# A change to a kernel

A Trainium2 kernel in raw Bass. Each change is traced through the code before it is run; then its result is given, and at the end why.

## The inputs

From the reference program:

~~~python
kernel_name = 'mk_decoder_preln_d1_seqx_r8_440bf5'
~~~

The reference program's inputs, by name, type and shape:

~~~text
x: float32 [32, 64, 512]
ctx_1024: float32 [32, 64, 128]
L0_attn_Wq_d: float32 [512, 12]
L0_attn_bq_d: float32 [12]
L0_attn_W_qk: float32 [12, 128]
L0_attn_b_qk: float32 [128]
L0_attn_Wkv_d: float32 [512, 4]
L0_attn_bkv_d: float32 [4]
L0_attn_Wv_u: float32 [4, 512]
L0_attn_bv_u: float32 [512]
L0_attn_Wo: float32 [512, 512]
L0_attn_bo: float32 [512]
L0_xattn_Wq: float32 [64, 64]
L0_xattn_Wk: float32 [64, 64]
L0_xattn_Wv: float32 [64, 64]
L0_xattn_Wskip: float32 [64, 64]
L0_ffn_lora_A: float32 [8, 16, 512]
L0_ffn_lora_B: float32 [8, 512, 16]
L0_ffn_W: float32 [512, 512]
L0_ffn_bias: float32 [512]
L0_ffn_lora_weights: float32 [8]
~~~

## The kernel

This version passes the check below. Parts that the changes do not touch are left out, as marked.

~~~python
from contextlib import ExitStack
import concourse.bass as bass
from concourse import mybir
F32 = mybir.dt.float32
BF16 = mybir.dt.bfloat16
ALU = mybir.AluOpType
ACT = mybir.ActivationFunctionType
AX_X = mybir.AxisListType.X
P = 128
B, S, D = 32, 64, 512
PAIRS = B * S // P
DC = D // P
H, LAT, QL = 32, 4, 12
HP = H // 2
HD = D // H
CD, CM = S, P
NL, RANK, ALPHA = 8, 16, 32
EPS = 1e-5
# ... lines 19 to 24 stand in the diff
def decoder(nc, io):
    x_d = io["x"].rearrange("b s d -> (b s) d")
    ctx_d = io["ctx_1024"].rearrange("b c m -> (b c) m")
    out_d = io["out"].rearrange("b s d -> (b s) d")
    es = ExitStack()
    with es:
        def sb(name, shape, dt=F32):
# ... lines 32 to 42 stand in the diff
        meanw = sb("meanw", [P, P])
        wqd = sb("wqd", [P, DC, QL])
        w13 = sb("w13", [QL + 1, P])
# ... lines 46 to 55 stand in the diff
        hmask = sb("hmask", [P, DC, H])
        vbd = sb("vbd", [P, DC, H, LAT])
# ... lines 58 to 61 left out
        mout = sb("mout", [P, D])
        cvec = sb("cvec", [P, D])
# ... lines 64 to 73 left out
        lbT = sb("lbT", [P, D])
        lw = sb("lw", [NL, 1])
        spread = sb("spread", [NL, P])
        coef = sb("coef", [P, 1])
        weff = sb("weff", [P, DC, D])
# ... lines 79 to 81 left out
        xin = two("xin", [P, D])
        st1 = sb("st1", [P, 6])
        mv1 = sb("mv1", [P, 2])
        rs1 = sb("rs1", [P, 2])
# ... lines 86 to 98 stand in the diff
        qst = two("qst", [P, H * S], BF16)
        mx0 = two("mx0", [P, 2, HP])
# ... lines 101 to 107 left out
        x1 = sb("x1", [P, D])
        st2 = sb("st2", [P, 6])
        mv2 = two("mv2", [P, 2])
        ve2 = sb("ve2", [P, 1])
        rs2 = two("rs2", [P, 1])
        x1c = two("x1c", [P, D])
        cin = two("cin", [P, CM])
# ... lines 115 to 122 stand in the diff
        pvn = sb("pvn", [P, DC, 2, CD])
        x2T = two("x2T", [P, DC, P])
# ... lines 125 to 128 left out
        x2s = sb("x2s", [P, D])
        x2b = sb("x2b", [P, D])
        y = two("y", [P, D])
        q_scr = [nc.dram_tensor(f"q_scr{u}", (2 * NPART, P, S), BF16, kind="Internal").ap() for u in range(2)]
# ... lines 133 to 142 stand in the diff
        ld_c = [sem(f"s_cin{u}") for u in range(2)]
        q_out = [sem(f"s_qout{u}") for u in range(2)]
        q_in = [sem(f"s_qin{u}") for u in range(2)]
# ... lines 146 to 166 stand in the diff
        @block.sync
        def _(sp):
            sp.dma_start(wqd[:], io["L0_attn_Wq_d"].rearrange("(c p) k -> p c k", p=P)).then_inc(s["ld_attn"], 16)
            sp.dma_start(w13[0:QL, :], io["L0_attn_W_qk"]).then_inc(s["ld_attn"], 16)
# ... lines 171 to 186 stand in the diff
                    sp.dma_start(m_scr[u], mx0T[u][:]).then_inc(m_out[u], 16)
                    sp.wait_ge(m_out[u], nth(n, 1))
                    sp.nop(nofuse=True)
                    for b in range(2):
                        sp.dma_start(qst[u][64 * b + KROWS:64 * b + KALL, :],
                                     m_scr[u].rearrange("(b a h) q -> b a (h q)", b=2, a=NPART)[b]).then_inc(m_in[u], 16)
                def p1_q(n, u):
# ... lines 194 to 200 stand in the diff
                    sp.wait_ge(q_out[u], nth(n, 1))
                    sp.nop(nofuse=True)
                    if has(n, u, 2):
                        sp.wait_ge(s["b0_1"], done(n, u, 2))
                        sp.nop(nofuse=True)
                    for b in range(2):
                        rows = q_scr[u][NPART * b:NPART * (b + 1)].rearrange("a (j h) q -> (a j) (h q)", j=LAT)
# ... lines 208 to 232 stand in the diff
        @block.gpsimd
        def _(pool):
            nc.gpsimd.memset(bq13[:], 1.0).then_inc(s["prep_pool"], 1)
            nc.gpsimd.memset(identf[:], 0.0)
            nc.gpsimd.memset(mhalf[:], -0.5)
# ... lines 238 to 244 stand in the diff
            for u in range(2):
# ... lines 246 to 255 stand in the diff
                                    pattern=[[-1, P]], channel_multiplier=1).then_inc(s["prep_pool"], 1)
# ... lines 257 to 266 stand in the diff
            def rstd(ve, var, out, wait_var, ve_done, rs_done, n, u):
                pool.wait_ge(s[wait_var], done(n, u))
                nc.gpsimd.tensor_tensor(ve, var, epsc[:], ALU.add).then_inc(s[ve_done], 1)
                pool.wait_ge(s[ve_done], done(n, u))
                nc.gpsimd.tensor_tensor(out, ve, mhalf[:], ALU.pow).then_inc(s[rs_done], 1)
            def step(r, n):
                def p1_rstd(n, u):
                    rstd(rs1[:, 1:2], mv1[:, 1:2], rs1[:, 0:1], "mv1", "ve1", "rs1", n, u)
                def p1_residual(n, u):
                    if not has(n, u, 1):
                        pool.wait_ge(s["cvec"], 1)
                    if has(n, u, 2):
                        pool.wait_ge(s["x1"], done(n, u, 2))
# ... lines 280 to 315 stand in the diff
                    nc.gpsimd.tensor_tensor(parts[0], x, one, ALU.mult).then_inc(s[h], 1)
                    pool.wait_ge(s[h], done(n, u))
                    nc.gpsimd.tensor_tensor(rest, x, parts[0], ALU.subtract).then_inc(s[rr], 1)
# ... lines 319 to 322 left out
                def p2_split(n, u):
                    if has(n, u, 1):
                        pool.wait_ge(s["mT0"], done(n, u, 1))
                    split(mx0[u][:], ones[:, 0:2 * HP].rearrange("p (b h) -> p b h", b=2), [mp0[:, :, k, :] for k in range(NPART)], mr0[:],
                          ("mx0_0", "mx0_1"), "mh0", "mm0", "mr0", "ml0", n, u)
                def p3_rstd(n, u):
                    if has(n, u, 2):
                        pool.wait_ge(s["rmat"], done(n, u, 2))
                        pool.wait_ge(s["g"], done(n, u, 2))
# ... lines 332 to 339 stand in the diff
                    rstd(ve3[:], mv3[:, 1:2], rs3[:], "mv3", "ve3", "rs3", n, u)
                def p5_bias(n, u):
                    pool.wait_ge(s["x2s"], done(n, u))
# ... lines 343 to 364 stand in the diff
        @block.scalar
        def _(act):
            act.dma_start(wvu[:], io["L0_attn_Wv_u"]).then_inc(s["ld_vo"], 16)
# ... lines 368 to 379 left out
            act.dma_start(lw[:], io["L0_ffn_lora_weights"].rearrange("(n a) -> n a", a=1)).then_inc(s["ld_ffn"], 16)
            act.dma_start(fbias[:], io["L0_ffn_bias"].rearrange("(a n) -> a n", a=1).broadcast_to([P, D])).then_inc(s["ld_ffn"], 16)
            act.wait_ge(s["wqdT_ps"], 1)
# ... lines 383 to 392 stand in the diff
                nc.scalar.copy(kq[q_, q_], M[2][q_, 0:64])
                nc.scalar.copy(wvbd[q_, q_], M[2][q_, 64:128])
                fin = nc.scalar.copy(wsbd[q_, q_], M[2][q_, 128:192])
            fin.then_inc(s["xw"], 1)
            act.wait_ge(s["mout_ps"], 1)
            nc.scalar.copy(mout[:], M[3][:]).then_inc(s["mout"], 1)
            for k in range(DC):
# ... lines 400 to 420 stand in the diff
                        act.wait_ge(s["b0_1"], done(n, u, 2))
                    nc.scalar.copy(cst[u][:], M[0][:].bitcast(BF16)[:, 0:P]).then_inc(s["cst"], 1)
                def p2_max(n, u):
                    act.wait_ge(s["mT0"], done(n, u))
                    if has(n, u, 2):
                        act.wait_ge(m_out[u], nth(n - 1, 1))
                    nc.scalar.copy(mx0T[u][:], M[1][:].bitcast(BF16)[0:2 * NPART * HP, 0:P]).then_inc(s["mx0T"], 1)
                def p3_exp(n, u, k):
                    act.wait_ge(s[f"b0_{k}"], done(n, u))
                    if has(n, u, 1):
                        act.wait_ge(s["pv0"], done(n, u, 1))
                    nc.scalar.activation(p0[:, k * WIDE:(k + 1) * WIDE], W[k][:], ACT.Exp,
                                         scale=float(LAT) ** -0.5).then_inc(s[f"e0_{k}"], 1)
                def p3_ctx(n, u):
                    act.wait_ge(s["ctxTb"], done(n, u))
                    if has(n, u, 1):
                        act.wait_ge(s["o"], done(n, u, 1))
                    nc.scalar.copy(ctxT[0:64, :], M[1][0:64, 0:P]).then_inc(s["ctx_lo"], 1)
                    nc.scalar.copy(ctxT[64:128, :], M[2][64:128, 0:P]).then_inc(s["ctx_hi"], 1)
# ... lines 440 to 448 left out
                def p4_exp(n, u):
                    act.wait_ge(s["xb"], done(n, u))
                    if has(n, u, 1):
                        act.wait_ge(s["pv1"], done(n, u, 1))
                    nc.scalar.activation(pt[:].rearrange("p b n -> p (b n)"), W[1][:], ACT.Exp,
                                         scale=float(CD) ** -0.5).then_inc(s["e1"], 1)
                def p5_x2(n, u):
                    act.wait_ge(s["x2"], done(n, u))
                    act.wait_ge(s["st3"], done(n, u))
# ... lines 458 to 493 stand in the diff
                ins = nc.vector.tensor_tensor(vbd[:, c], hmask[:, c].unsqueeze(2).broadcast_to([P, H, LAT]),
                                              wvuT[:, c].unsqueeze(1).broadcast_to([P, H, LAT]), ALU.mult)
            ins.then_inc(s["vbd"], 1)
            dve.wait_ge(s["coef"], 1)
            dve.wait_ge(s["lbT_ps"], 1)
            nc.vector.tensor_scalar(lbT[:], W[0][:, 0:D], coef[:], None, ALU.mult).then_inc(s["lbT"], 1)
            dve.wait_ge(s["cvec_ps"], 1)
            nc.vector.tensor_tensor(cvec[:], W[0][:, 512:1024], bo[:], ALU.add).then_inc(s["cvec"], 1)
# ... lines 502 to 504 left out
                nc.vector.tensor_tensor(weff[:, k], M[k % 2][:], weff[:, k], ALU.add).then_inc(s["weff"], 1)
            dve.wait_ge(s["wmean_ps"], 1)
            for k in range(DC):
                nc.vector.tensor_tensor(weff[:, k], weff[:, k], M[2][:], ALU.subtract).then_inc(s["wcen"], 1)
            def step(r, n):
                def p1_norm(n, u):
# ... lines 511 to 514 left out
                    nc.vector.bn_aggr(mv1[:], st1[:]).then_inc(s["mv1"], 1)
                def p1_xn(n, u):
                    dve.wait_ge(s["rs1"], done(n, u))
# ... lines 518 to 523 stand in the diff
                        dve.wait_ge(s["ml0"], done(n, u, 2))
                    nc.vector.tensor_reduce(mx0[u][:, b, :], W[b][:].rearrange("p (h k) -> p h k", k=S), AX_X, ALU.max)\
                        .then_inc(s[f"mx0_{b}"], 1)
                def p3_ctx(n, u):
# ... lines 528 to 535 left out
                def p3_x1(n, u):
                    dve.wait_ge(s["o"], done(n, u))
                    dve.wait_ge(s["x0b"], done(n, u))
                    nc.vector.tensor_tensor(x1[:], M[2][:], x0b[u][:], ALU.add).then_inc(s["x1"], 1)
# ... lines 540 to 550 left out
                    nc.vector.tensor_scalar(x1c[u][:], x1[:], mv2[u][:, 0:1], None, ALU.subtract).then_inc(s["x1c"], 1)
                def p4_max(n, u):
                    dve.wait_ge(s["xa"], done(n, u))
                    if has(n, u, 1):
# ... lines 555 to 560 stand in the diff
                        dve.wait_ge(s["skip"], done(n, u, 1))
                    nc.vector.scalar_tensor_tensor(rmat[:], wsbd[:], rs2[u][:], identf[:], ALU.mult, ALU.add).then_inc(s["rmat"], 1)
                def p4_x2(n, u):
# ... lines 564 to 577 left out
                def p5_stats(n, u):
# ... lines 579 to 585 left out
                def p5_y(n, u):
                    dve.wait_ge(s["ffn"], done(n, u))
                    dve.wait_ge(s["rs3"], done(n, u))
                    dve.wait_ge(s["x2b"], done(n, u))
# ... lines 590 to 617 stand in the diff
            mm = nc.tensor.matmul
            tr = nc.tensor.transpose
            pe.wait_ge(s["prep_pool"], 4)
# ... lines 621 to 625 left out
            pe.wait_ge(s["ld_ffn"], 128)
            for c in range(DC):
                ins = tr(M[1][:, c * LAT:(c + 1) * LAT], wvu[:, c * P:(c + 1) * P], identf[0:LAT, 0:LAT])
# ... lines 629 to 635 stand in the diff
                ins = mm(M[0][:, c * P:(c + 1) * P], wqdT[:, c * P:(c + 1) * P], w13p[0:QL, :], start=True, stop=True)
            ins.then_inc(s["wqc_ps"], 1)
            pe.wait_ge(s["ld_x"], 112)
# ... lines 639 to 665 left out
            ins.then_inc(s["wmean_ps"], 1)
            pe.wait_ge(s["wcen"], DC)
# ... lines 668 to 674 stand in the diff
                    ins.then_inc(s["xT"], 1)
# ... lines 676 to 688 stand in the diff
                        pe.wait_ge(s["pvn" if b == 0 else "e1"], done(n, u, 3))
                    elif has(n, u, 2):
# ... lines 691 to 695 left out
                    rows = slice(64 * b, 64 * b + KROWS)
# ... lines 697 to 700 left out
                def p2_maxT(n, u):
# ... lines 702 to 742 left out
                def p3_out(n, u):
                    pe.wait_ge(s["ctx_lo"], done(n, u))
                    pe.wait_ge(s["ctx_hi"], done(n, u))
                    mm(M[2][:], ctxT[:], mout[:], start=True, stop=True).then_inc(s["o"], 1)
                def p4_gv(n, u):
                    pe.wait_ge(s["x1"], done(n, u))
                    pe.wait_ge(ld_c[u], nth(n, 1))
                    mm(M[2][:, 0:CM], kq[:], cin[u][:], start=True, stop=True)
                    mm(M[2][:, CM:CM + P], cin[u][:], wvbd[:], start=True, stop=True).then_inc(s["gv"], 1)
                def p4_a(n, u):
# ... lines 753 to 758 left out
                    for b in range(2):
                        rows = slice(64 * b, 64 * b + 64)
                        for c in range(DC):
                            col = b * 512 + c * P
                            ins = mm(W[0][:, col:col + P], x1c[u][rows, c * P:(c + 1) * P], g[rows, :], start=True, stop=True)
                    ins.then_inc(s["xa"], 1)
                def p4_b(n, u):
                    if not last(n, u):
                        pe.wait_ge(s["e0_1"], done(n, u, -1))
                    else:
# ... lines 769 to 783 stand in the diff
                    pe.wait_ge(s["rmat"], done(n, u))
                    for c in range(DC):
                        ins = mm(M[3][:, c * P:(c + 1) * P], x1c[u][:, c * P:(c + 1) * P], rmat[:], start=True, stop=True)
                    ins.then_inc(s["skip"], 1)
                def p4_values(n, u):
# ... lines 789 to 791 left out
                    for b in range(2):
                        for c in range(DC):
                            col = b * 512 + c * (CD + 1)
                            ins = mm(W[0][:, col:col + CD + 1], pt[:, b, c * P:(c + 1) * P], v65[u][:, b, :], start=True, stop=True)
                    ins.then_inc(s["pv1"], 1)
                def p5_x2(n, u):
                    pe.wait_ge(s["x2T"], done(n, u))
# ... lines 799 to 843 stand in the diff
        "L0_xattn_Wv", "L0_xattn_Wskip", "L0_ffn_lora_A", "L0_ffn_lora_B", "L0_ffn_W", "L0_ffn_bias",
        "L0_ffn_lora_weights"]
def kernel(**inputs):
# ... lines 847 to 851 left out
    arrays, io = {}, {}
    for name in _INS:
        a = _np.ascontiguousarray(inputs[name])
        arrays[f"in_{name}"] = a
        io[name] = nc.dram_tensor(f"in_{name}", a.shape, _mybir.dt.from_np(a.dtype), kind="ExternalInput").ap()
# ... lines 857 to 860 left out
~~~

## The check

Each version is built for the chip and then run in the instruction-level simulator with its race detector on. The run must end, and the outputs must be finite and agree with the reference within bounds. A version can fail by a data race, a semaphore race, a deadlock, NaN or inf, wrong values, a read of memory that it has not written, or a refusal by the build. The simulator fills memory that was never written with NaN and refuses most reads of bytes that still belong to an earlier tile. The race detector takes semaphore waits and drains, with what follows from them, as order. Queue order serves between TensorE's matmuls and transposes, except in the row-tile case below; on another engine it does not order a compute instruction's write after an earlier compute instruction's read, whatever the distance. It also counts as data races, when nothing orders them, two engines on one PSUM bank and 32-partition quadrant, reads included; two matmuls from different row tiles of one tiling mode into one bank and quadrant; and two Pool instructions in which different Q7 cores both read or both write the same 16 partitions, the cores being counted from each operand's start partition. A wait on an engine's compute instruction covers its earlier compute instructions. Most reads of SBUF or PSUM bytes last written under another tensor's name are refused, padding included.

## Change 1, to the kernel above

~~~diff
--- before.py
+++ after.py
@@ -19,6 +19,7 @@
 NPART = 3
 KROWS = NPART * NPART * LAT
 KALL = KROWS + NPART
+MROWS = DC * 2 * NPART
 WIDE = 2 * 512
 def done(n, u, back=0):
     return 2 * n + (u + 1 - back)
@@ -32,11 +33,14 @@
             return es.enter_context(nc.sbuf_tensor(name, shape, dt))
         def sem(name):
             return es.enter_context(nc.semaphore(name))
+        cmask = sb("cmask", [MROWS, DC, P])
+        bsel4 = sb("bsel4", [MROWS, DC, 2])
+        nsel = sb("nsel", [MROWS, 2])
+        nselb = sb("nselb", [MROWS, 2], BF16)
         identf = sb("identf", [P, P])
         ident = sb("ident", [P, P], BF16)
-        negid = sb("negid", [P, P], BF16)
         half36 = sb("half36", [P, 2, KROWS], BF16)
-        half5 = sb("half5", [P, 2, LAT + 1])
+        half5 = sb("half5", [P, 2, LAT])
         mhalf = sb("mhalf", [P, 1])
         epsc = sb("epsc", [P, 1])
         ones = sb("ones", [P, P])
@@ -46,10 +50,8 @@
         w13p = sb("w13p", [QL + 1, P])
         bq13 = sb("bq13", [QL + 1, 1])
         wqdT = sb("wqdT", [QL, D])
-        wqc = sb("wqc", [P, DC, P])
-        bqc = sb("bqc", [P, 1])
-        wkv = sb("wkv", [P, DC, LAT])
-        bkv = sb("bkv", [P, LAT])
+        wqc = sb("wqc", [P, DC, P + LAT])
+        bqc = sb("bqc", [P, P + LAT])
         wvu = sb("wvu", [LAT, D])
         vT = sb("vT", [P, DC * LAT + DC])
         wvuT = vT[:, 0:DC * LAT].rearrange("p (c j) -> p c j", j=LAT)
@@ -86,13 +88,10 @@
         xn = two("xn", [P, D])
         x0b = two("x0b", [P, D])
         xnT = sb("xnT", [P, DC, P])
-        q32 = sb("q32", [P, P])
-        qr = sb("qr", [P, 2, S])
+        qc = sb("qc", [P, P + LAT])
+        qr = sb("qr", [P, P + LAT])
+        qcp = sb("qcp", [P, NPART, P + LAT], BF16)
         qpart = two("qpart", [P, 2, NPART, S], BF16)
-        c32 = sb("c32", [P, LAT])
-        c5 = sb("c5", [P, LAT + 1])
-        cr = sb("cr", [P, LAT])
-        cs = sb("cs", [P, NPART, NPART, LAT], BF16)
         ctile = two("ctile", [P, 2, S], BF16)
         cbd = two("cbd", [P, 2, LAT + 1])
         cst = two("cst", [P, P], BF16)
@@ -115,8 +114,9 @@
         g = sb("g", [P, CM])
         v65 = two("v65", [P, 2, CD + 1])
         mx1 = sb("mx1", [P, 2, DC])
-        mr1 = sb("mr1", [P, 2, DC])
-        mp1 = sb("mp1", [P, NPART, 2, DC], BF16)
+        mr1 = sb("mr1", [P, DC, 2])
+        mp1 = sb("mp1", [P, DC, 2, NPART], BF16)
+        mexp = sb("mexp", [MROWS, DC, P], BF16)
         pt = sb("pt", [P, 2, D])
         rmat = sb("rmat", [P, P])
         rden1 = sb("rden1", [P, 2, DC])
@@ -133,10 +133,10 @@
         m_scr = [nc.dram_tensor(f"m_scr{u}", (2 * NPART * HP, P), BF16, kind="Internal").ap() for u in range(2)]
         W = [es.enter_context(nc.psum_tensor(f"wide{k}", [P, WIDE], F32)) for k in range(2)]
         M = [es.enter_context(nc.psum_tensor(f"bank{k}", [P, 512], F32)) for k in range(4)]
-        names = """ld_attn ld_vo ld_x ld_ffn prep_pool wqdT_ps wvuT_ps cols_ps wqc_ps xw_ps lbT_ps mout_ps w13p halves cvec_ps wT_ps lora_ps wmean_ps wqdT wvuT coef wqc xw mout wT vbd lbT cvec weff wcen
-        st1 mv1 ve1 rs1 xn xT xnT x0b qc q32 qh c32 qr qm ql c5 ch cr cm cl cbd ctile cstT cst
+        names = """ld_attn ld_vo ld_x ld_ffn prep_pool wqdT_ps wvuT_ps cols_ps wqc_ps xw_ps lbT_ps mout_ps w13p halves bsel4 nsel nselb cvec_ps wT_ps lora_ps wmean_ps wqdT wvuT coef wqc xw mout wT vbd lbT cvec weff wcen
+        st1 mv1 ve1 rs1 xn xT xnT x0b qc_ps qc qh qr qm ql cbd ctile qT qpart cstT cst
         a0_0 a0_1 mx0_0 mx0_1 mh0 mr0 mm0 ml0 mT0 mx0T b0_0 b0_1 e0_0 e0_1 pv0 rden0 ctxn ctxTa ctxTb ctx_lo ctx_hi
-        o x1 st2 mv2 ve2 rs2 x1c gv g v xa mx1 mh1 mr1 mm1 ml1 xb e1 rmat skip pv1 rden1 pvn x2T
+        o x1 st2 mv2 ve2 rs2 x1c gv g v xa mx1 mh1 mr1 mm1 ml1 mT1 mexp xb e1 rmat skip pv1 rden1 pvn x2T
         x2 st3 mv3 ve3 rs3 x2s ffn x2b y"""
         s = {n: sem("s_" + n) for n in names.split()}
         ld_x = [sem(f"s_xin{u}") for u in range(2)]
@@ -146,21 +146,22 @@
         m_out = [sem(f"s_mout{u}") for u in range(2)]
         m_in = [sem(f"s_min{u}") for u in range(2)]
         y_out = [sem(f"s_stored{u}") for u in range(2)]
-        steps = PAIRS + 4
+        PHASES = 6
+        FIRST = PHASES + 2
         def run(eng, step):
             def pairs(i):
-                return [(i - k) // 2 if 0 <= i - k < PAIRS else None for k in range(5)]
-            for i in range(6):
+                return [(i - k) // 2 if 0 <= i - k < PAIRS else None for k in range(PHASES)]
+            for i in range(FIRST):
                 step(i % 2, pairs(i))
-            with eng.Fori(3, PAIRS // 2) as j:
+            with eng.Fori(FIRST // 2, PAIRS // 2) as j:
                 for r in range(2):
-                    step(r, [j + (r - k) // 2 if (r - k) // 2 else j for k in range(5)])
-            for i in range(PAIRS, steps):
+                    step(r, [j + (r - k) // 2 if (r - k) // 2 else j for k in range(PHASES)])
+            for i in range(PAIRS, PAIRS + PHASES - 1):
                 step(i % 2, pairs(i))
         def has(n, u, back):
             return not isinstance(n, int) or 2 * n + u >= back
-        def last(n, u):
-            return isinstance(n, int) and 2 * n + u == PAIRS - 1
+        def last(n, u, ahead=1):
+            return isinstance(n, int) and 2 * n + u + ahead >= PAIRS
         def nth(n, k):
             return n * (16 * k) + 16 * k
         block = es.enter_context(nc.Block())
@@ -171,16 +172,9 @@
             sp.dma_start(w13[QL:QL + 1, :], io["L0_attn_b_qk"].rearrange("(a n) -> a n", a=1)).then_inc(s["ld_attn"], 16)
             sp.wait_ge(s["prep_pool"], 1)
             sp.dma_start(bq13[0:QL, :], io["L0_attn_bq_d"].rearrange("(n a) -> n a", a=1)).then_inc(s["ld_attn"], 16)
-            sp.dma_start(wkv[:], io["L0_attn_Wkv_d"].rearrange("(c p) k -> p c k", p=P)).then_inc(s["ld_attn"], 16)
-            sp.dma_start(bkv[:], io["L0_attn_bkv_d"].rearrange("(a n) -> a n", a=1).broadcast_to([P, LAT])).then_inc(s["ld_attn"], 16)
+            sp.dma_start(wqc[:, :, P:P + LAT], io["L0_attn_Wkv_d"].rearrange("(c p) k -> p c k", p=P)).then_inc(s["ld_attn"], 16)
+            sp.dma_start(bqc[:, P:P + LAT], io["L0_attn_bkv_d"].rearrange("(a n) -> a n", a=1).broadcast_to([P, LAT])).then_inc(s["ld_attn"], 16)
             def step(r, n):
-                def p1_load(n, u):
-                    if has(n, u, 2):
-                        sp.wait_ge(s["xn"], done(n, u, 2))
-                        sp.nop(nofuse=True)
-                        sp.wait_ge(s["x0b"], done(n, u, 2))
-                        sp.nop(nofuse=True)
-                    sp.dma_start(xin[u][:], x_d[bass.ds((n * 2 + u) * P, P), :]).then_inc(ld_x[u], 16)
                 def p2_max(n, u):
                     sp.wait_ge(s["mx0T"], done(n, u))
                     sp.nop(nofuse=True)
@@ -194,7 +188,7 @@
                     if has(n, u, 2):
                         sp.wait_ge(q_in[u], nth(n - 1, 6))
                         sp.nop(nofuse=True)
-                    sp.wait_ge(s["ql"], done(n, u))
+                    sp.wait_ge(s["qpart"], done(n, u))
                     sp.nop(nofuse=True)
                     sp.dma_start(q_scr[u].rearrange("k p q -> p k q"),
                                  qpart[u][:].rearrange("p b a q -> p (b a) q")).then_inc(q_out[u], 16)
@@ -208,25 +202,16 @@
                         for part in range(NPART):
                             r0 = 64 * b + part * NPART * LAT
                             sp.dma_start(qst[u][r0:r0 + NPART * LAT, :], rows).then_inc(q_in[u], 16)
-                def p4_load(n, u):
-                    if has(n, u, 2):
-                        sp.wait_ge(s["gv"], done(n, u, 2))
-                        sp.nop(nofuse=True)
-                    sp.dma_start(cin[u][:], ctx_d[bass.ds((n * 2 + u) * P, P), :]).then_inc(ld_c[u], 16)
                 def p5_store(n, u):
                     sp.wait_ge(s["y"], done(n, u))
                     sp.nop(nofuse=True)
                     sp.dma_start(out_d[bass.ds((n * 2 + u) * P, P), :], y[u][:]).then_inc(y_out[u], 16)
-                if n[0] is not None:
-                    p1_load(n[0], r)
                 if n[2] is not None:
-                    p4_load(n[2], r)
+                    p2_max(n[2], r)
                 if n[1] is not None:
-                    p2_max(n[1], 1 - r)
-                if n[0] is not None:
-                    p1_q(n[0], r)
-                if n[4] is not None:
-                    p5_store(n[4], r)
+                    p1_q(n[1], 1 - r)
+                if n[5] is not None:
+                    p5_store(n[5], 1 - r)
             run(sp, step)
             for u in range(2):
                 sp.wait_ge(y_out[u], nth(PAIRS // 2 - 1, 1))
@@ -238,7 +223,6 @@
             nc.gpsimd.memset(epsc[:], EPS)
             nc.gpsimd.memset(ones[:], 1.0)
             nc.gpsimd.memset(meanw[:], 1.0 / D)
-            nc.gpsimd.memset(c5[:], 1.0)
             for t_ in (half36, half5, kq, wvbd, wsbd):
                 nc.gpsimd.memset(t_[:], 0.0)
             nc.gpsimd.memset(spread[:], 1.0)
@@ -246,10 +230,17 @@
                 nc.gpsimd.memset(ctile[u][:], 0.0)
                 nc.gpsimd.memset(qst[u][:], 0.0)
                 nc.gpsimd.memset(v65[u][:], 1.0)
+                nc.gpsimd.memset(cbd[u][:], 0.0)
+            nc.gpsimd.memset(cmask[:], 1.0)
+            nc.gpsimd.memset(bsel4[:], 1.0)
             nc.gpsimd.memset(hmask[:], 1.0).then_inc(s["prep_pool"], 1)
             pool.wait_ge(s["prep_pool"], 2)
             nc.gpsimd.affine_select(out=hmask[:], in_=hmask[:], compare_op=ALU.is_ge, fill=0.0, base=0,
                                     pattern=[[P, DC], [-HD, 2], [-2 * HD, HP]], channel_multiplier=1)
+            nc.gpsimd.affine_select(out=cmask[:], in_=cmask[:], compare_op=ALU.is_ge, fill=0.0, base=0,
+                                    pattern=[[-2 * NPART, DC], [0, P]], channel_multiplier=1)
+            nc.gpsimd.affine_select(out=bsel4[:], in_=bsel4[:], compare_op=ALU.is_ge, fill=0.0, base=0,
+                                    pattern=[[-2 * NPART, DC], [-NPART, 2]], channel_multiplier=1)
             nc.gpsimd.affine_select(out=spread[:], in_=spread[:], compare_op=ALU.is_ge, fill=0.0, base=0,
                                     pattern=[[1, P]], channel_multiplier=-RANK)
             nc.gpsimd.affine_select(out=identf[:], in_=identf[:], compare_op=ALU.not_equal, fill=1.0, base=0,
@@ -257,10 +248,13 @@
             pool.wait_ge(s["prep_pool"], 3)
             nc.gpsimd.affine_select(out=hmask[:], in_=hmask[:], compare_op=ALU.is_ge, fill=0.0, base=HD - 1,
                                     pattern=[[-P, DC], [HD, 2], [2 * HD, HP]], channel_multiplier=-1)
+            nc.gpsimd.affine_select(out=cmask[:], in_=cmask[:], compare_op=ALU.is_ge, fill=0.0, base=2 * NPART - 1,
+                                    pattern=[[2 * NPART, DC], [0, P]], channel_multiplier=-1)
+            nc.gpsimd.affine_select(out=bsel4[:], in_=bsel4[:], compare_op=ALU.is_ge, fill=0.0, base=NPART - 1,
+                                    pattern=[[2 * NPART, DC], [NPART, 2]], channel_multiplier=-1).then_inc(s["bsel4"], 1)
             nc.gpsimd.affine_select(out=spread[:], in_=spread[:], compare_op=ALU.is_ge, fill=0.0, base=RANK - 1,
                                     pattern=[[-1, P]], channel_multiplier=RANK)
-            nc.gpsimd.tensor_copy(ident[:], identf[:])
-            nc.gpsimd.tensor_scalar(negid[:], identf[:], -1.0, 0.0, ALU.mult, ALU.add).then_inc(s["prep_pool"], 1)
+            nc.gpsimd.tensor_copy(ident[:], identf[:]).then_inc(s["prep_pool"], 1)
             pool.wait_ge(s["ld_attn"], 96)
             nc.gpsimd.tensor_copy(w13p[:].rearrange("c (j h) -> c j h", j=LAT),
                                   w13[:].rearrange("c (h j) -> c j h", j=LAT)).then_inc(s["w13p"], 1)
@@ -280,36 +274,28 @@
                     pool.wait_ge(ld_x[u], nth(n, 1))
                     nc.gpsimd.tensor_tensor(x0b[u][:], xin[u][:], cvec[:], ALU.add).then_inc(s["x0b"], 1)
                 def p1_q(n, u):
+                    one = ones[:, 0:1].broadcast_to([P, P + LAT])
                     pool.wait_ge(s["qh"], done(n, u))
-                    nc.gpsimd.tensor_tensor(qr[:], q32[:].rearrange("p (b q) -> p b q", b=2), qpart[u][:, :, 0, :], ALU.subtract).then_inc(s["qr"], 1)
+                    if has(n, u, 1):
+                        pool.wait_ge(s["qT"], done(n, u, 1))
+                    nc.gpsimd.tensor_tensor(qr[:], qc[:], qcp[:, 0, :], ALU.subtract).then_inc(s["qr"], 1)
+                    if has(n, u, 2):
+                        pool.wait_ge(s["pv0"], done(n, u, 2))
+                    nc.gpsimd.tensor_tensor(cbd[u][:, :, 0:LAT], qc[:, P:P + LAT].unsqueeze(1).broadcast_to([P, 2, LAT]),
+                                            half5[:], ALU.mult).then_inc(s["cbd"], 1)
                     pool.wait_ge(s["qr"], done(n, u))
-                    nc.gpsimd.tensor_tensor(qpart[u][:, :, 1, :], qr[:], ones[:].rearrange("p (b q) -> p b q", b=2), ALU.mult).then_inc(s["qm"], 1)
+                    nc.gpsimd.tensor_tensor(qcp[:, 1, :], qr[:], one, ALU.mult).then_inc(s["qm"], 1)
                     pool.wait_ge(s["qm"], done(n, u))
-                    nc.gpsimd.tensor_tensor(qpart[u][:, :, 2, :], qr[:], qpart[u][:, :, 1, :], ALU.subtract).then_inc(s["ql"], 1)
-                def p1_c(n, u):
-                    pool.wait_ge(s["c32"], done(n, u))
-                    nc.gpsimd.tensor_tensor(c5[:, 0:LAT], c32[:], bkv[:], ALU.add).then_inc(s["c5"], 1)
-                    pool.wait_ge(s["c5"], done(n, u))
-                    c_all = c5[:, 0:LAT].unsqueeze(1).broadcast_to([P, NPART, LAT])
-                    r_all = cr[:].unsqueeze(1).broadcast_to([P, NPART, LAT])
-                    ones12 = ones[:, 0:NPART * LAT].rearrange("p (a j) -> p a j", j=LAT)
-                    nc.gpsimd.tensor_tensor(cs[:, 0], c_all, ones12, ALU.mult).then_inc(s["ch"], 1)
-                    if has(n, u, 2):
-                        pool.wait_ge(s["pv0"], done(n, u, 2))
-                    nc.gpsimd.tensor_tensor(cbd[u][:], c5[:].unsqueeze(1).broadcast_to([P, 2, LAT + 1]),
-                                            half5[:], ALU.mult).then_inc(s["cbd"], 1)
-                    pool.wait_ge(s["ch"], done(n, u))
-                    nc.gpsimd.tensor_tensor(cr[:], c5[:, 0:LAT], cs[:, 0, 0], ALU.subtract).then_inc(s["cr"], 1)
-                    pool.wait_ge(s["cr"], done(n, u))
-                    nc.gpsimd.tensor_tensor(cs[:, 1], r_all, ones12, ALU.mult).then_inc(s["cm"], 1)
-                    pool.wait_ge(s["cm"], done(n, u))
-                    nc.gpsimd.tensor_tensor(cs[:, 2], r_all, cs[:, 1], ALU.subtract).then_inc(s["cl"], 1)
-                    pool.wait_ge(s["cl"], done(n, u))
+                    nc.gpsimd.tensor_tensor(qcp[:, 2, :], qr[:], qcp[:, 1, :], ALU.subtract).then_inc(s["ql"], 1)
                     if has(n, u, 2):
                         pool.wait_ge(s["cstT"], done(n, u, 2))
-                    nc.gpsimd.tensor_tensor(ctile[u][:, :, 0:KROWS],
-                                            cs[:].rearrange("p b a j -> p (b a j)").unsqueeze(1).broadcast_to([P, 2, KROWS]),
-                                            half36[:], ALU.mult).then_inc(s["ctile"], 1)
+                    pool.wait_ge(s["ql"], done(n, u))
+                    for b in range(2):
+                        ins = nc.gpsimd.tensor_tensor(
+                            ctile[u][:, b, 0:KROWS].rearrange("p (k a j) -> p k a j", k=NPART, a=NPART),
+                            qcp[:, :, P:P + LAT].unsqueeze(2).broadcast_to([P, NPART, NPART, LAT]),
+                            half36[:, b, :].rearrange("p (k a j) -> p k a j", k=NPART, a=NPART), ALU.mult)
+                    ins.then_inc(s["ctile"], 1)
                 def split(x, one, parts, rest, sx, h, mid, rr, low, n, u):
                     for k in sx:
                         pool.wait_ge(s[k], done(n, u))
@@ -332,8 +318,9 @@
                     rstd(ve2[:], mv2[u][:, 1:2], rs2[u][:], "mv2", "ve2", "rs2", n, u)
                 def p4_split(n, u):
                     if has(n, u, 1):
-                        pool.wait_ge(s["xb"], done(n, u, 1))
-                    split(mx1[:], ones[:, 0:2 * DC].rearrange("p (b c) -> p b c", b=2), [mp1[:, k] for k in range(NPART)], mr1[:], ("mx1",), "mh1", "mm1", "mr1", "ml1", n, u)
+                        pool.wait_ge(s["mT1"], done(n, u, 1))
+                    split(mx1[:].rearrange("p b c -> p c b"), ones[:, 0:2 * DC].rearrange("p (c b) -> p c b", b=2),
+                          [mp1[:, :, :, k] for k in range(NPART)], mr1[:], ("mx1",), "mh1", "mm1", "mr1", "ml1", n, u)
                 def p5_rstd(n, u):
                     if has(n, u, 1):
                         pool.wait_ge(s["y"], done(n, u, 1))
@@ -343,22 +330,22 @@
                     if has(n, u, 1):
                         pool.wait_ge(s["y"], done(n, u, 1))
                     nc.gpsimd.tensor_tensor(x2b[:], x2s[:], fbias[:], ALU.add).then_inc(s["x2b"], 1)
+                if n[2] is not None:
+                    p2_split(n[2], r)
+                if n[1] is not None:
+                    p1_q(n[1], 1 - r)
+                if n[5] is not None:
+                    p5_rstd(n[5], 1 - r)
+                if n[5] is not None:
+                    p5_bias(n[5], 1 - r)
                 if n[0] is not None:
                     p1_rstd(n[0], r)
-                if n[1] is not None:
-                    p2_split(n[1], 1 - r)
-                if n[4] is not None:
-                    p5_rstd(n[4], r)
-                    p5_bias(n[4], r)
-                if n[0] is not None:
-                    p1_q(n[0], r)
-                    p1_c(n[0], r)
-                if n[3] is not None:
-                    p4_split(n[3], 1 - r)
+                if n[4] is not None:
+                    p4_split(n[4], r)
                 if n[0] is not None:
                     p1_residual(n[0], r)
-                if n[2] is not None:
-                    p3_rstd(n[2], r)
+                if n[3] is not None:
+                    p3_rstd(n[3], 1 - r)
             pool.wait_ge(s["halves"], 1)
             pool.wait_ge(s["ld_ffn"], 16 * 8)
             run(pool, step)
@@ -383,10 +370,10 @@
             nc.scalar.copy(wqdT[:], M[0][0:QL, :]).then_inc(s["wqdT"], 1)
             act.wait_ge(s["cols_ps"], 1)
             nc.scalar.copy(vT[:], M[1][:, 0:DC * LAT + DC]).then_inc(s["wvuT"], 1)
-            nc.scalar.copy(bqc[:], M[1][:, 32:33])
+            nc.scalar.copy(bqc[:, 0:P], M[1][:, 128:128 + P])
             nc.scalar.mul(coef[:], M[1][:, 33:34], float(ALPHA) / RANK).then_inc(s["coef"], 1)
             act.wait_ge(s["wqc_ps"], 1)
-            nc.scalar.copy(wqc[:].rearrange("p c n -> p (c n)"), M[0][:]).then_inc(s["wqc"], 1)
+            nc.scalar.copy(wqc[:, :, 0:P], M[0][:].rearrange("p (c n) -> p c n", c=DC)).then_inc(s["wqc"], 1)
             act.wait_ge(s["xw_ps"], 1)
             for b in range(2):
                 q_ = slice(64 * b, 64 * b + 64)
@@ -400,21 +387,36 @@
                 act.wait_ge(s["wT_ps"], k + 1)
                 nc.scalar.copy(weff[:, k], W[k // 2][:, (k % 2) * 512:(k % 2) * 512 + 512]).then_inc(s["wT"], 1)
             def step(r, n):
+                def p1_load(n, u):
+                    if has(n, u, 2):
+                        act.wait_ge(s["xn"], done(n, u, 2))
+                        act.nop(nofuse=True)
+                        act.wait_ge(s["x0b"], done(n, u, 2))
+                        act.nop(nofuse=True)
+                    act.dma_start(xin[u][:], x_d[bass.ds((n * 2 + u) * P, P), :]).then_inc(ld_x[u], 16)
+                def p4_load(n, u):
+                    if has(n, u, 2):
+                        act.wait_ge(s["gv"], done(n, u, 2))
+                        act.nop(nofuse=True)
+                    act.dma_start(cin[u][:], ctx_d[bass.ds((n * 2 + u) * P, P), :]).then_inc(ld_c[u], 16)
                 def p1_xT(n, u):
                     act.wait_ge(s["xT"], done(n, u))
                     if has(n, u, 1):
-                        act.wait_ge(s["qc"], done(n, u, 1))
+                        act.wait_ge(s["qc_ps"], done(n, u, 1))
                     nc.scalar.copy(xnT[:].rearrange("p c t -> p (c t)"), M[0][:]).then_inc(s["xnT"], 1)
                 def p1_q(n, u):
                     act.wait_ge(s["qc"], done(n, u))
                     if has(n, u, 1):
-                        act.wait_ge(s["qr"], done(n, u, 1))
-                        act.wait_ge(s["c5"], done(n, u, 1))
-                    nc.scalar.activation(q32[:], M[0][:, 0:P], ACT.Identity, bias=bqc[:]).then_inc(s["q32"], 1)
+                        act.wait_ge(s["qT"], done(n, u, 1))
+                        act.wait_ge(s["ctile"], done(n, u, 1))
+                    nc.scalar.copy(qcp[:, 0, :], qc[:]).then_inc(s["qh"], 1)
+                def p1_qT(n, u):
+                    act.wait_ge(s["qT"], done(n, u))
                     if has(n, u, 2):
                         act.wait_ge(q_out[u], nth(n - 1, 1))
-                    nc.scalar.activation(qpart[u][:, :, 0, :], M[0][:, 0:P].rearrange("p (b q) -> p b q", b=2), ACT.Identity, bias=bqc[:]).then_inc(s["qh"], 1)
-                    nc.scalar.copy(c32[:], M[0][:, P:P + LAT]).then_inc(s["c32"], 1)
+                    nc.scalar.copy(qpart[u][:].rearrange("p b a q -> p a b q"),
+                                   M[0][:].bitcast(BF16)[:, P:P + NPART * P].rearrange("p (a b q) -> p a b q", a=NPART, b=2))\
+                        .then_inc(s["qpart"], 1)
                 def p1_c(n, u):
                     act.wait_ge(s["cstT"], done(n, u))
                     if has(n, u, 2):
@@ -458,36 +460,48 @@
                     if has(n, u, 1):
                         act.wait_ge(s["x2b"], done(n, u, 1))
                     nc.scalar.activation(x2s[:], M[3][:], ACT.Identity, bias=mv2[u][:, 0:1]).then_inc(s["x2s"], 1)
-                if n[3] is not None:
-                    p4_gv(n[3], 1 - r)
                 if n[0] is not None:
-                    p1_xT(n[0], r)
-                if n[4] is not None:
-                    p5_x2(n[4], r)
+                    p1_load(n[0], r)
+                if n[3] is not None:
+                    p4_load(n[3], 1 - r)
+                if n[1] is not None:
+                    p1_xT(n[1], 1 - r)
+                if n[4] is not None:
+                    p4_gv(n[4], r)
+                if n[3] is not None:
+                    p3_exp(n[3], 1 - r, 0)
+                if n[1] is not None:
+                    p1_q(n[1], 1 - r)
+                if n[5] is not None:
+                    p5_x2(n[5], 1 - r)
+                if n[3] is not None:
+                    p3_exp(n[3], 1 - r, 1)
                 if n[2] is not None:
-                    p3_exp(n[2], r, 0)
-                if n[0] is not None:
-                    p1_q(n[0], r)
-                if n[2] is not None:
-                    p3_exp(n[2], r, 1)
+                    p2_max(n[2], r)
                 if n[1] is not None:
-                    p2_max(n[1], 1 - r)
-                if n[0] is not None:
-                    p1_c(n[0], r)
-                if n[2] is not None:
-                    p3_ctx(n[2], r)
-                if n[3] is not None:
-                    p4_exp(n[3], 1 - r)
+                    p1_qT(n[1], 1 - r)
+                if n[1] is not None:
+                    p1_c(n[1], 1 - r)
+                if n[3] is not None:
+                    p3_ctx(n[3], 1 - r)
+                if n[4] is not None:
+                    p4_exp(n[4], r)
             run(act, step)
         @block.vector
         def _(dve):
             dve.wait_ge(s["prep_pool"], 2)
             for b in range(2):
+                for u in range(2):
+                    nc.vector.memset(cbd[u][64 * b:64 * b + 64, b, LAT:LAT + 1], 1.0)
                 nc.vector.memset(half36[64 * b:64 * b + 64, b, :], 1.0)
                 nc.vector.memset(half5[64 * b:64 * b + 64, b, :], 1.0)
                 for u in range(2):
                     ins = nc.vector.memset(ctile[u][64 * b:64 * b + 64, b, KROWS:KALL], -1.0)
             ins.then_inc(s["halves"], 1)
+            dve.wait_ge(s["bsel4"], 1)
+            nc.vector.tensor_reduce(nsel[:], bsel4[:].rearrange("p c b -> p b c"), AX_X, ALU.add).then_inc(s["nsel"], 1)
+            dve.wait_ge(s["nsel"], 1)
+            nc.vector.tensor_scalar(nselb[:], nsel[:], -1.0, None, ALU.mult).then_inc(s["nselb"], 1)
             dve.wait_ge(s["wvuT"], 1)
             dve.wait_ge(s["prep_pool"], 4)
             for c in range(DC):
@@ -518,6 +532,13 @@
                     if has(n, u, 2):
                         dve.wait_ge(s["xT"], done(n, u, 2))
                     nc.vector.tensor_scalar(xn[u][:], xin[u][:], mv1[:, 0:1], rs1[:, 0:1], ALU.subtract, ALU.mult).then_inc(s["xn"], 1)
+                def p1_qc(n, u):
+                    dve.wait_ge(s["qc_ps"], done(n, u))
+                    if has(n, u, 1):
+                        dve.wait_ge(s["qr"], done(n, u, 1))
+                        dve.wait_ge(s["cbd"], done(n, u, 1))
+                        dve.wait_ge(s["qh"], done(n, u, 1))
+                    nc.vector.tensor_tensor(qc[:], M[0][:, 0:P + LAT], bqc[:], ALU.add).then_inc(s["qc"], 1)
                 def p2_max(n, u, b):
                     dve.wait_ge(s[f"a0_{b}"], done(n, u))
                     if has(n, u, 2):
@@ -555,6 +576,12 @@
                         dve.wait_ge(s["ml1"], done(n, u, 1))
                     nc.vector.tensor_reduce(mx1[:].rearrange("p b c -> p (b c)"), W[0][:].rearrange("p (c m) -> p c m", m=CM),
                                             AX_X, ALU.max).then_inc(s["mx1"], 1)
+                def p4_expand(n, u):
+                    dve.wait_ge(s["mT1"], done(n, u))
+                    if has(n, u, 1):
+                        dve.wait_ge(s["xb"], done(n, u, 1))
+                    nc.vector.tensor_tensor(mexp[:], M[0][:].bitcast(BF16)[0:MROWS, 0:P].unsqueeze(1).broadcast_to([MROWS, DC, P]),
+                                            cmask[:], ALU.mult).then_inc(s["mexp"], 1)
                 def p4_rmat(n, u):
                     dve.wait_ge(s["rs2"], done(n, u))
                     if has(n, u, 1):
@@ -590,28 +617,32 @@
                     if has(n, u, 2):
                         dve.wait_ge(y_out[u], nth(n - 1, 1))
                     nc.vector.scalar_tensor_tensor(y[u][:], M[3][:], rs3[:], x2b[:], ALU.mult, ALU.add).then_inc(s["y"], 1)
-                if n[3] is not None:
-                    p4_rmat(n[3], 1 - r)
+                if n[2] is not None:
+                    p2_max(n[2], r, 0)
+                if n[2] is not None:
+                    p2_max(n[2], r, 1)
+                if n[1] is not None:
+                    p1_qc(n[1], 1 - r)
+                if n[5] is not None:
+                    p5_stats(n[5], 1 - r)
                 if n[0] is not None:
                     p1_norm(n[0], r)
-                if n[1] is not None:
-                    p2_max(n[1], 1 - r, 0)
+                if n[4] is not None:
+                    p4_max(n[4], r)
+                if n[3] is not None:
+                    p3_ctx(n[3], 1 - r)
                 if n[0] is not None:
                     p1_xn(n[0], r)
-                if n[1] is not None:
-                    p2_max(n[1], 1 - r, 1)
-                if n[4] is not None:
-                    p5_stats(n[4], r)
-                if n[2] is not None:
-                    p3_ctx(n[2], r)
-                if n[4] is not None:
-                    p5_y(n[4], r)
-                if n[3] is not None:
-                    p4_max(n[3], 1 - r)
-                if n[2] is not None:
-                    p3_x1(n[2], r)
-                if n[3] is not None:
-                    p4_x2(n[3], 1 - r)
+                if n[4] is not None:
+                    p4_expand(n[4], r)
+                if n[5] is not None:
+                    p5_y(n[5], 1 - r)
+                if n[3] is not None:
+                    p3_x1(n[3], 1 - r)
+                if n[4] is not None:
+                    p4_rmat(n[4], r)
+                if n[4] is not None:
+                    p4_x2(n[4], r)
             run(dve, step)
         @block.tensor
         def _(pe):
@@ -629,7 +660,7 @@
             ins = tr(M[1][:, DC * LAT:DC * LAT + DC], bvr[:], identf[0:DC, 0:DC])
             ins.then_inc(s["wvuT_ps"], 1)
             pe.wait_ge(s["w13p"], 1)
-            mm(M[1][:, 32:33], w13p[:], bq13[:], start=True, stop=True)
+            mm(M[1][:, 128:128 + P], bq13[:].broadcast_to([QL + 1, P]), w13p[:], start=True, stop=True)
             mm(M[1][:, 33:34], spread[:], lw[:], start=True, stop=True).then_inc(s["cols_ps"], 1)
             pe.wait_ge(s["wqdT"], 1)
             for c in range(DC):
@@ -668,7 +699,9 @@
             def step(r, n):
                 def p1_xT(n, u):
                     pe.wait_ge(s["xn"], done(n, u))
-                    if has(n, u, 1):
+                    if has(n, u, 4):
+                        pe.wait_ge(s["mexp"], done(n, u, 4))
+                    elif has(n, u, 1):
                         pe.wait_ge(s["cst"], done(n, u, 1))
                     for c in range(DC):
                         ins = tr(M[0][:, c * P:(c + 1) * P], xn[u][:, c * P:(c + 1) * P], identf[:])
@@ -676,13 +709,14 @@
                 def p1_qc(n, u):
                     pe.wait_ge(s["xnT"], done(n, u))
                     for c in range(DC):
-                        mm(M[0][:, 0:P], wqc[:, c], xnT[:, c], start=(c == 0), stop=(c == DC - 1))
-                    for c in range(DC):
-                        ins = mm(M[0][:, P:P + LAT], xnT[:, c], wkv[:, c], start=(c == 0), stop=(c == DC - 1))
-                    ins.then_inc(s["qc"], 1)
+                        ins = mm(M[0][:, 0:P + LAT], xnT[:, c], wqc[:, c], start=(c == 0), stop=(c == DC - 1))
+                    ins.then_inc(s["qc_ps"], 1)
                 def p1_cT(n, u):
+                    pe.wait_ge(s["ql"], done(n, u))
+                    for k in range(NPART):
+                        ins = tr(M[0][:].bitcast(BF16)[:, (1 + k) * P:(2 + k) * P], qcp[:, k, 0:P], ident[:])
+                    ins.then_inc(s["qT"], 1)
                     pe.wait_ge(s["ctile"], done(n, u))
-                    pe.wait_ge(s["c32"], done(n, u))
                     tr(M[0][:].bitcast(BF16)[:, 0:P], ctile[u][:].rearrange("p b k -> p (b k)"), ident[:]).then_inc(s["cstT"], 1)
                 def p2_scores(n, u, b):
                     if has(n, u, 3):
@@ -769,15 +803,19 @@
                         pe.wait_ge(s["e1"], done(n, u, 1))
                     for b in range(2):
                         rows = slice(64 * b, 64 * b + 64)
-                        mm(W[1][:, b * 512:(b + 1) * 512], g[rows, :], x1c[u][rows, :], start=True, stop=False, skip_group_check=True)
+                        mm(W[1][:, b * 512:(b + 1) * 512], g[rows, :], x1c[u][rows, :], start=True, stop=False)
+                    pe.wait_ge(s["mexp"], done(n, u))
+                    for b in range(2):
+                        ins = mm(W[1][:, b * 512:(b + 1) * 512], nselb[:, b:b + 1].broadcast_to([MROWS, P]),
+                                 mexp[:].rearrange("p c n -> p (c n)"), start=False, stop=True)
+                    ins.then_inc(s["xb"], 1)
+                def p4_maxT(n, u):
+                    if not last(n, u, 3):
+                        pe.wait_ge(s["cst"], done(n, u, -3))
+                    else:
+                        pe.wait_ge(s["mexp"], done(n, u, 1))
                     pe.wait_ge(s["ml1"], done(n, u))
-                    for b in range(2):
-                        for c in range(DC):
-                            col = b * 512 + c * P
-                            for k in range(NPART):
-                                ins = mm(W[1][:, col:col + P], mp1[:, k, b, c:c + 1].broadcast_to([P, P]), negid[:],
-                                         start=False, stop=(k == NPART - 1), skip_group_check=True)
-                    ins.then_inc(s["xb"], 1)
+                    tr(M[0][:].bitcast(BF16)[0:MROWS, 0:P], mp1[:].rearrange("p c b k -> p (c b k)"), ident[:]).then_inc(s["mT1"], 1)
                 def p4_skip(n, u):
                     if has(n, u, 1):
                         pe.wait_ge(s["y"], done(n, u, 1))
@@ -799,45 +837,53 @@
                     for c in range(DC):
                         ins = tr(M[3][:, c * P:(c + 1) * P], x2T[u][:, c, :], identf[:])
                     ins.then_inc(s["x2"], 1)
-                def p5_ffn(n, u):
-                    pe.wait_ge(s["x2s"], done(n, u))
-                    for c in range(DC):
+                def p5_ffn(n, u, half):
+                    if half == 0:
+                        pe.wait_ge(s["x2s"], done(n, u))
+                    for c in range(half * DC // 2, (half + 1) * DC // 2):
                         ins = mm(M[3][:], x2T[u][:, c, :], weff[:, c], start=(c == 0), stop=(c == DC - 1))
-                    ins.then_inc(s["ffn"], 1)
-                if n[3] is not None:
-                    p4_gv(n[3], 1 - r)
+                    if half == 1:
+                        ins.then_inc(s["ffn"], 1)
                 if n[1] is not None:
-                    p2_scores(n[1], 1 - r, 0)
-                    p2_scores(n[1], 1 - r, 1)
-                if n[4] is not None:
-                    p5_x2(n[4], r)
-                if n[0] is not None:
-                    p1_xT(n[0], r)
+                    p1_xT(n[1], 1 - r)
+                if n[4] is not None:
+                    p4_gv(n[4], r)
                 if n[2] is not None:
-                    p3_scores(n[2], r, 0)
-                if n[0] is not None:
-                    p1_qc(n[0], r)
+                    p2_scores(n[2], r, 0)
                 if n[2] is not None:
-                    p3_scores(n[2], r, 1)
-                if n[4] is not None:
-                    p5_ffn(n[4], r)
+                    p2_scores(n[2], r, 1)
                 if n[1] is not None:
-                    p2_maxT(n[1], 1 - r)
+                    p1_qc(n[1], 1 - r)
+                if n[5] is not None:
+                    p5_x2(n[5], 1 - r)
+                if n[3] is not None:
+                    p3_scores(n[3], 1 - r, 0)
+                if n[3] is not None:
+                    p3_scores(n[3], 1 - r, 1)
+                if n[4] is not None:
+                    p4_a(n[4], r)
                 if n[2] is not None:
-                    p3_values(n[2], r)
-                if n[3] is not None:
-                    p4_a(n[3], 1 - r)
-                if n[0] is not None:
-                    p1_cT(n[0], r)
-                if n[2] is not None:
-                    p3_ctxT(n[2], r)
-                if n[3] is not None:
-                    p4_b(n[3], 1 - r)
-                if n[2] is not None:
-                    p3_out(n[2], r)
-                if n[3] is not None:
-                    p4_skip(n[3], 1 - r)
-                    p4_values(n[3], 1 - r)
+                    p2_maxT(n[2], r)
+                if n[3] is not None:
+                    p3_values(n[3], 1 - r)
+                if n[1] is not None:
+                    p1_cT(n[1], 1 - r)
+                if n[5] is not None:
+                    p5_ffn(n[5], 1 - r, 0)
+                if n[3] is not None:
+                    p3_ctxT(n[3], 1 - r)
+                if n[4] is not None:
+                    p4_maxT(n[4], r)
+                if n[5] is not None:
+                    p5_ffn(n[5], 1 - r, 1)
+                if n[3] is not None:
+                    p3_out(n[3], 1 - r)
+                if n[4] is not None:
+                    p4_b(n[4], r)
+                if n[4] is not None:
+                    p4_skip(n[4], r)
+                if n[4] is not None:
+                    p4_values(n[4], r)
             run(pe, step)
 _INS = ["x", "ctx_1024", "L0_attn_Wq_d", "L0_attn_bq_d", "L0_attn_W_qk", "L0_attn_b_qk", "L0_attn_Wkv_d",
         "L0_attn_bkv_d", "L0_attn_Wv_u", "L0_attn_bv_u", "L0_attn_Wo", "L0_attn_bo", "L0_xattn_Wq", "L0_xattn_Wk",
~~~

### Trace

1. The diff in order.
 - Constants and buffers: MROWS = 24. New cmask, bsel4, nsel, nselb, mexp, qc, qcp. wqc becomes [P, DC, 132] and bqc [P, 132]. negid, wkv, bkv, q32, c32, c5, cr and cs go. mp1 and mr1 are relaid.
 - Semaphores: bsel4, nsel, nselb, qc_ps, qT, qpart, mT1 and mexp added; q32, c32, c5, ch, cr, cm and cl gone.
 - Pipeline: five phases become six, with eight peeled steps.
 - sync: the two loads move to the scalar queue; p1_q waits on qpart.
 - Pool: new masks in the prologue; p1_q and p1_c merge; p4_split takes a new layout.
 - ACT: p1_load, p4_load, p1_q and p1_qT. DVE: nselb, p1_qc and p4_expand.
 - PE: bias row into M[1], p1_qc, p1_cT, p4_b, p4_maxT, and a halved p5_ffn. All engines get new step orders.

2. Are the Wkv columns loaded before use? The ld_attn DMAs are wqd, two for w13, bq13, wqc[:, :, P:] and bqc[:, P:], which makes 6 × 16 = 96. Pool waits 96 before w13p, PE waits w13p, and everything later follows from PE. The DMA and the ACT copies write disjoint columns. Closed.

3. Is the bias row right? lhsT is bq13 broadcast to [13, 128] and rhs is w13p [13, 128], so M[1][:, 128:256] holds the bias in every partition. Columns 0:20 (vT), column 33 (coef) and 128:256 do not overlap, and cols_ps comes after both matmuls. Closed.

4. Masks. cmask keeps p - 6c >= 0 and 5 - p + 6c >= 0, so c = p // 6. bsel4 keeps 0 <= p - 6c - 3b <= 2. The transpose of "p (c b k)" gives row 6c + 3b + k, which matches both. The second selects follow `pool.wait_ge(s["prep_pool"], 3)`. The increment on bsel4 covers cmask as the earlier instruction, and DVE waits on it. nselb is -1 on the rows of b. The sum over 24 rows gives minus the three parts of the maximum at (c, b, n), which is what negid produced.

5. cbd. Pool's memset to 0 precedes the second prep_pool increment. DVE waits 2 and sets column LAT on the diagonal halves. Pool waits on halves, then writes only columns 0:LAT, so the readers see every byte written.

6. p4_b row tiles. g[rows, :] has K = 64, starting at partitions 0 and 64, and mexp has K = 24 at partition 0. In bank b = 1 of W[1], a matmul from rows 64:128 is followed by one from rows 0:24. Is that two row tiles of one mode? The first is a 64-row tile and the second a 32-row tile, so the modes differ; the check names only tiles of one mode. start=True covers all 512 columns and start=False adds over the same 512. No fault is shown here.

7. First trips. At i = 0 only n[0] = 0 (u = 0) exists: ACT loads, DVE runs p1_norm, Pool p1_rstd, DVE p1_xn. At i = 1, n[1] = 0 (u = 0): PE p1_xT (xn >= 1), ACT p1_xT, PE p1_qc, DVE p1_qc (qc = 1), ACT p1_q (qh = 1), Pool p1_q (qr, qm, ql = 1), PE p1_cT. No cycle appears up to there. The peeled steps 0..7 and the loop from j = 4 agree: at r = 0, k = 1, (0 - 1) // 2 = -1 gives j - 1, u = 1. The tail 16..20 drains five phases.

8. Now bank M[0], which all of these share. PE, in p1_cT: `pe.wait_ge(s["ql"], done(n, u))`, three transposes into bf16 columns 128:512 with qT incremented, then `pe.wait_ge(s["ctile"], done(n, u))` and `tr(M[0][:].bitcast(BF16)[:, 0:P], ...)`. ACT, in p1_qT: `act.wait_ge(s["qT"], done(n, u))`, then a copy that reads M[0] bf16 columns 128:512 into qpart. Bytes 256:1024 and bytes 0:256 are disjoint, but both lie in the one 2 KiB bank, on all four quadrants.

9. Does anything put the cstT transpose after the qpart read? PE waits only on ql and ctile between them. ctile comes from Pool, whose waits in p1_q are qh, qT (back 1), qr, pv0 (back 2), qm, cstT (back 2) and ql. None is qpart of this pair. At pair 0 the back waits do not exist at all, so Pool reaches ctile = 1 from ql = 1 alone. qpart is waited on only by sync, which feeds q_scr and then the scores of the next step. The old `pe.wait_ge(s["c32"], done(n, u))`, which put this transpose behind ACT's reads of M[0], is among the removed lines.

10. Does the reverse order hold, the ACT read after the cstT write? ACT waits on qT (and on q_out from the third pair), and qT is incremented before the cstT transpose is issued. ACT waits on cstT only in p1_c, after p1_qT. So neither order holds. The gap is also short: Pool's two ctile products start from ql, the same event that lets PE start the qT transposes, while the ACT copy streams 384 elements after qT. The Trainium skill's PSUM page says that a TensorE write and a ScalarE read on one bank and quadrant collide even at disjoint columns, and that the hardware does not arbitrate.

11. The other M[0] handovers. mT1 waits on cst of the pair three later, so it is behind ACT's p1_c and, on that queue, behind p1_qT. The next xT waits on mexp back 4, which follows from mT1; the early ones wait on cst. qc_ps is behind xnT, and the qT write is behind ql, which follows from qc. These close; only the pair from step 8 stays open.

12. Forecast: the mask algebra, loads and pipeline indices hold. The PE transpose to cst and the ACT copy to qpart meet in bank 0 with no order between them, from pair 0 on and on every schedule, since the waits themselves are missing. Nothing found earlier in the run stops it first. The race detector is expected to report a PSUM bank conflict.

Verdict before the run: it fails with a data race (chance of passing: 4 in 100).

### Result

The version failed with a data race.

~~~text
PsumBankConflict: PSUM bank conflict (core 0): Activation READ(bank0) and the earlier PE WRITE(bank0) both use PSUM bank 4, partitions 0-31, and nothing orders them: the earlier instruction is PE instruction #66 and engine Activation is only synchronized with PE instructions through #65.
Prior Instruction I-2356 :  PE Matmult wait:S[s_ctile]>=1 out=[dt.bfloat16@bank0_set:[[1024, 128], [1, 128]]] in=[dt.bfloat16@ident_set:[[128, 128], [1, 128]], dt.bfloat16@ctile0_set:[[128, 128], [1, 128]]] start_tensor_calc=True stop_tensor_calc=True is_transpose=True tile_size=(128, 128) tile_position=(0, 0)  update:S[s_cstT]++1
Current Instruction I-1023 : ACT TensorCopy wait:S[s_qT]>=1 out=[dt.bfloat16@qpart0_set:[[384, 128], [64, 3], [192, 2], [1, 64]]] in=[dt.bfloat16@bank0_set+128:[[1024, 128], [1, 384]]]  update:S[s_qpart]++1
~~~

## Trying a fix

Steps 8 to 10 name it: PE #66 is the cstT transpose waiting on s_ctile; I-1023 is ACT's qpart copy, ordered only through #65, the last qT transpose. PE needs a qpart wait. Separately, p1_residual at step i waits for x1 of step i+1, so it moves one phase later.

~~~diff
--- before.py
+++ after.py
@@ -343,6 +343,6 @@
                 if n[4] is not None:
                     p4_split(n[4], r)
-                if n[0] is not None:
-                    p1_residual(n[0], r)
+                if n[1] is not None:
+                    p1_residual(n[1], 1 - r)
                 if n[3] is not None:
                     p3_rstd(n[3], 1 - r)
@@ -717,4 +717,5 @@
                         ins = tr(M[0][:].bitcast(BF16)[:, (1 + k) * P:(2 + k) * P], qcp[:, k, 0:P], ident[:])
                     ins.then_inc(s["qT"], 1)
+                    pe.wait_ge(s["qpart"], done(n, u))
                     pe.wait_ge(s["ctile"], done(n, u))
                     tr(M[0][:].bitcast(BF16)[:, 0:P], ctile[u][:].rearrange("p b k -> p (b k)"), ident[:]).then_inc(s["cstT"], 1)
~~~

The qpart wait orders ACT's read before the bank 0 write, and ACT reaches it using only earlier PE work. Unmoved, the residual of pair 2 would hold Pool before rs1 of pair 3, which DVE needs in p1_xn before x1 of pair 0: a deadlock. With n[1] the x1 wait falls in the same step, behind nothing Pool still owes. Left-out waits and the mixed row tiles in p4_b remain risks. Chance of passing: 80 in 100.

The patched version passed the check.

The run confirms that the two hunks together pass; neither was run alone, so the deadlock that the first removes rests on the code, and the patched version was not run on a chip. The `qpart` wait cures the race, giving up any overlap of ACT's copy with the `cstT` transpose and the PE work queued behind it. Waiting for `cstT` in ACT's `p1_qT` would supply the opposite order. The residual starts one step later; the six phases remain.

## Why change 1 failed

The rule comes from the check and the Trainium skill's PSUM page: two engines may not use one bank and quadrant unordered, even at different bytes. Before the change `pe.wait_ge(s["c32"], done(n, u))` held this transpose behind ACT's reads. A chip is exposed too: the page reports an error and wrong read data when such accesses overlap; this kernel on a chip is not run.

The second fault's rule is that an engine must not wait for a result that depends on work queued behind that wait.

The trace in hindsight. The forecast was right, and steps 8 to 10 decided it. Step 12 is false in "the mask algebra, loads and pipeline indices hold": x1 moved from `n[2]` to `n[3]`, while `p1_residual` stayed at `n[0]` and still waits for `x1` back 2. At pair 2 it waits for 1, which only step 3 can supply, so by the code Pool would deadlock. Step 7 stopped its trips at i = 1, one short of this. The patched version lacks that fault, since it issues `p1_residual` with `n[1]`. Its pass also settles the doubt of step 6 for the checker, as `p4_b` is the same there.

To carry over. When a change merges work into a shared PSUM bank or moves a phase to a later step, check every pair of engines on the bank for an order despite disjoint columns, and recheck each back-wait against the step that now issues its producer.
